# A change to a kernel

A Trainium2 kernel in raw Bass for eight cores. Each change is traced through the code before it is run; then its result is given, and at the end why.

## The inputs

From the reference program:

~~~python
kernel_name = 'mk_seq_preln_d1_jaxref_1024_ffd16d'
def setup_inputs(seed: int = 0):
    np.random.seed(seed)
    _w = jnp.asarray
    def _L0_attn_setup():
        import jax, jax.numpy as jnp
        import numpy as np
        HEADS = 16
        key = jax.random.key(seed)
        k1, k2, k3 = jax.random.split(key, 3)
        B, N, C = (4, 4096, 1024)
        x = jax.random.normal(k1, (B, N, C), dtype=jnp.float32)
        w_qkv = jax.random.normal(k2, (3 * C, C), dtype=jnp.float32) * C ** (-0.5)
        w_proj = jax.random.normal(k3, (C, C), dtype=jnp.float32) * C ** (-0.5)
        b_proj = jnp.zeros((C,), dtype=jnp.float32)
        return {'x': x, 'w_qkv': w_qkv, 'w_proj': w_proj, 'b_proj': b_proj}
    _L0_attn_in = _L0_attn_setup()
    def _L0_ffn_setup():
        import jax, jax.numpy as jnp
        import numpy as np
        B, S, D = (4, 2048, 1024)
        N_EXPERTS, EXPERT_SIZE = (16, 256)
        WIDTH = N_EXPERTS * EXPERT_SIZE
        key = jax.random.key(seed)
        k_x, k_w1, k_w2, k_g = jax.random.split(key, 4)
        x = jax.random.normal(k_x, (B, S, D), dtype=jnp.float32)
        w1 = jax.random.normal(k_w1, (D, WIDTH), dtype=jnp.float32) / np.sqrt(D).astype(np.float32)
        b1 = jnp.zeros((WIDTH,), dtype=jnp.float32)
        w2 = jax.random.normal(k_w2, (WIDTH, D), dtype=jnp.float32) / np.sqrt(WIDTH).astype(np.float32)
        b2 = jnp.zeros((D,), dtype=jnp.float32)
        return {'x': x, 'w1': w1, 'b1': b1, 'w2': w2, 'b2': b2}
    _L0_ffn_in = _L0_ffn_setup()
    _d = {
        "L0_attn_x": _L0_attn_in["x"],
        "L0_attn_w_qkv": _L0_attn_in["w_qkv"],
        "L0_attn_w_proj": _L0_attn_in["w_proj"],
        "L0_attn_b_proj": _L0_attn_in["b_proj"],
        "L0_ffn_w1": _L0_ffn_in["w1"],
        "L0_ffn_b1": _L0_ffn_in["b1"],
        "L0_ffn_w2": _L0_ffn_in["w2"],
        "L0_ffn_b2": _L0_ffn_in["b2"],
    }
    _x0 = _d["L0_attn_x"]
    _d["L0_attn_x"] = jax.random.normal(jax.random.fold_in(jax.random.key(seed), 1), (8, 4096, 1024), dtype=_x0.dtype)
    del _x0
    return _d
~~~

## The kernel

This version passes the check below. Parts that the changes do not touch are left out, as marked.

~~~python
import numpy as np
from contextlib import ExitStack
import concourse.bass as bass
import concourse.mybir as mybir
from concourse.bass_utils import run_bass_kernel_spmd
F32 = mybir.dt.float32
BF16 = mybir.dt.bfloat16
AF = mybir.ActivationFunctionType
ALU = mybir.AluOpType
B = 8
N = 4096
C = 1024
CK = C // 128
W = 4096
WK = W // 128
NB = 512
# ... lines 17 to 23 left out
KB = 1024
def gq(i, j):
    if i < 2:
        return 8 * i + j
    if i < 5:
        return 24 * i + j
    if i == 5:
        return (120, 121, 122, 123, 140, 181, 182, 183)[j]
    return 184 + j if i == 6 else 173 + j
def gkv(i, s, jt):
    if i == 0:
        return 16 + 4 * jt + s
    if i == 1:
        return 32 + 4 * s + jt
    if i < 5:
# ... lines 39 to 47 stand in the diff
    return (f + 1) // 4
def evicted_by_scalar(f):
    return f + 1 - (f + 1) // 4
def scaled_by_vector(b, c):
# ... lines 52 to 56 left out
NG = 192
NPRE = 2
def build_nc():
    nc = bass.Bass("TRN2", target_bir_lowering=False)
    xb_h = nc.dram_tensor("xb", [NBLK, 128, CK, NB], F32, kind="ExternalInput")
    wq_h = nc.dram_tensor("wq", [128, CK, C], F32, kind="ExternalInput")
    wkv_h = nc.dram_tensor("wkv", [4, 128, CK, 512], F32, kind="ExternalInput")
    wp_h = nc.dram_tensor("wp", [128, CK, C], F32, kind="ExternalInput")
# ... lines 65 to 67 left out
    w2_h = nc.dram_tensor("w2", [NQ, 128, QW, C], F32, kind="ExternalInput")
# ... lines 69 to 80 left out
    with st:
        def S(name):
            return st.enter_context(nc.semaphore(name))
        base = (nc.sbuf_base + 63) // 64 * 64
        def AT(name, shape, dt, off):
            return nc.alloc_sbuf_tensor_at(name, shape, dt, offset=base + off)
        O_W1 = 0
        O_WK = 64 * KB
        O_WV = 80 * KB
        O_WP = 96 * KB
        O_WQ = 112 * KB
        O_KV = 128 * KB
        O_XA = 144 * KB
        O_L0 = 160 * KB
        O_L1 = 168 * KB
        O_QO = 176 * KB
        O_T = 184 * KB
# ... lines 98 to 105 left out
        wq_sb = AT("wq_sb", [128, CK, C], BF16, O_WQ)
        kt = AT("kt", [128, NSUB, C], BF16, O_KV)
        vt = AT("vt", [128, NSUB, C], BF16, O_KV + 8 * KB)
        xa = AT("xa", [128, 2, CK, NB], BF16, O_XA)
        lnx0 = AT("lnx0", [128, CK, NB], BF16, O_L0)
        lnx1 = AT("lnx1", [128, CK, NB], BF16, O_L1)
        lnx7 = AT("lnx7", [128, CK, NB], BF16, O_XA + 8 * KB)
        lnx = [lnx0, lnx1, lnx0, lnx1, lnx0, lnx1, lnx0, lnx7]
        qpre = AT("qpre", [128, 2, 4, NB], BF16, O_W1)
        qlate = AT("qlate", [128, 3, 4, NB], BF16, O_WV)
        qout = AT("qout", [128, 2, 4, NB], BF16, O_QO)
        xsq = AT("xsq", [128, 2, NB], BF16, O_T)
        sumx = AT("sumx", [128, NB], F32, O_T + 2 * KB)
        sums = AT("sums", [128, NB], F32, O_T + 4 * KB)
        hl = AT("hl", [128, 4, NB], BF16, O_T + 6 * KB)
        hf = AT("hf", [128, 2, NB], BF16, O_T + 6 * KB)
        fold_a = AT("fold_a", [128, NB], F32, O_T + 8 * KB)
        var = AT("var", [128, NB], F32, O_T + 10 * KB)
        rstd = AT("rstd", [128, NB], F32, O_T + 12 * KB)
        tmp = [AT("tmp0", [128, NB], F32, O_T + 14 * KB), AT("tmp1", [128, NB], F32, O_D)]
        x0f = AT("x0f", [128, CK, NB], F32, O_W1)
        xc0 = AT("xc0", [128, CK, NB], BF16, O_W1 + 16 * KB)
        sqp = AT("sqp", [128, NPRE, CK, NB], BF16, O_W1 + 24 * KB)
# ... lines 129 to 134 stand in the diff
        w2_sb = [AT("w2_0", [128, QW, C], BF16, O_WK), AT("w2_1", [128, QW, C], BF16, O_WV),
                 AT("w2_2", [128, QW, C], BF16, O_WP), AT("w2_3", [128, QW, C], BF16, O_WQ)]
        m_raw = AT("m_raw", [128, CK, C], BF16, O_WK)
        m_sb = AT("m_sb", [128, CK, C], BF16, O_KV)
# ... lines 139 to 143 left out
        fold_b = AT("fold_b", [128, NB], F32, O_T + 2 * KB)
        tmp2v = AT("tmp2v", [128, NB], F32, O_T)
        tmp2p = AT("tmp2p", [128, NB], F32, O_T + 2 * KB)
        tmp2 = AT("tmp2", [128, 2, NB], F32, O_T + 4 * KB)
        ln2 = AT("ln2", [128, CK, NB], BF16, O_T + 8 * KB)
        dsum = AT("dsum", [128, NB], F32, O_KA)
        zt = AT("zt", [128, NB], F32, O_KA + 2 * KB)
        dhl = AT("dhl", [128, 2, NB], BF16, O_D)
        sumx2 = AT("sumx2", [128, NB], F32, O_KA)
        sums2 = AT("sums2", [128, NB], F32, O_KA + 2 * KB)
        var2 = AT("var2", [128, NB], F32, O_KA)
        rstd2 = AT("rstd2", [128, NB], F32, O_KA + 2 * KB)
# ... lines 156 to 165 left out
        PB = [st.enter_context(nc.psum_tensor(f"PB{k}", [128, 512], F32)) for k in range(8)]
        PSX = PB[6]
        PSS = PB[7]
        s_ones = S("s_ones")
        s_cst = S("s_cst")
        s_wq = [S(f"s_wq{k}") for k in range(CK)]
        s_wkv = [S(f"s_wkv{k}") for k in range(4)]
        s_w1 = S("s_w1")
        s_wp = S("s_wp")
        s_w2 = [S(f"s_w2_{k}") for k in range(NQ)]
# ... lines 176 to 181 stand in the diff
        s_xadd = S("s_xadd")
        s_shl = S("s_shl")
        s_fold = S("s_fold")
        s_fold2 = S("s_fold2")
        s_folded2 = S("s_folded2")
        s_mmst = S("s_mmst")
        s_msq = S("s_msq")
        s_rowv = S("s_rowv")
        s_rstd = S("s_rstd")
        s_rown = S("s_rown")
        s_pa1 = S("s_pa1")
        s_lnx = S("s_lnx")
        s_mmg = S("s_mmg")
        s_gev = S("s_gev")
# ... lines 196 to 243 left out
        def dve_then(inst):
            inst.then_inc(s_dve, 1)
            n_dve[0] += 1
            nc.vector.wait_ge(s_dve, n_dve[0])
        def act_then(inst):
# ... lines 249 to 254 stand in the diff
            return (None, tmp2[:, 0, :], None, tmp2[:, 1, :], None, tmp2p[:, :],
                    tmp2[:, 0, :], tmp2[:, 1, :])[c]
# ... lines 257 to 265 stand in the diff
                mm = T.matmul(PSS[:, :], onesA[:, :], sqp[:, i, c, :],
                              start=(c == 0), stop=(c == CK - 1))
                if c == CK - 1:
# ... lines 269 to 276 stand in the diff
                    T.matmul(PSS[:, :], onesA[:, :], hf[:, 1, :],
                             start=True, stop=True).then_inc(s_mmst, 1)
                    return
                T.matmul(PSX[:, :], onesA[:, :], hl[:, 0, :], start=True, stop=False)
                T.matmul(PSX[:, :], onesA[:, :], hl[:, 1, :], start=False, stop=True)
                T.matmul(PSS[:, :], onesA[:, :], hl[:, 2, :], start=True, stop=False)
                T.matmul(PSS[:, :], onesA[:, :], hl[:, 3, :],
                         start=False, stop=True).then_inc(s_mmst, 1)
            def q_first(i):
# ... lines 286 to 313 stand in the diff
                    T.wait_ge(s_lnx, 8 * i + 8)
                for jt in range(first, last):
                    g = gkv(i, s, jt)
# ... lines 317 to 323 stand in the diff
                                      start=(c == 0), stop=(c == CK - 1))
# ... lines 325 to 331 stand in the diff
                                  kt[:, s, p * 128:(p + 1) * 128],
                                  start=(n == 0 and p % 4 == 0),
                                  stop=(n == NT - 1 and p % 4 == 3), skip_group_check=True)
                mm.then_inc(s_mmctx, 1)
            def ksums():
                T.wait_ge(s_khl, 1)
                T.wait_ge(s_lnx, 8 * NBLK)
                for j in range(CK):
                    for k in range(2):
                        mm = T.matmul(PSX[:, j:j + 1], khl[:, k, j * 128:(j + 1) * 128],
# ... lines 342 to 369 left out
            def proj(b):
                for j in range(CK):
# ... lines 372 to 377 left out
                    for p in range(CK):
                        if j == 0:
                            T.wait_ge(s_qz, 8 * b + p + 1)
                        mm = T.matmul(PB[4 + j % 2][:, :], m_sb[:, p, j * 128:(j + 1) * 128],
                                      qz[:, p, :], start=(p == 0), stop=(p == CK - 1))
                    mm.then_inc(s_mmproj, 1)
            def stats2(b):
                T.wait_ge(s_shl2, b + 1)
                if b >= 1:
                    T.wait_ge(s_lnx2, 8 * b)
                    T.matmul(PSX[:, :], onesA[:, :], hf2[:, 0, :], start=True, stop=True)
# ... lines 389 to 391 left out
                T.matmul(PSX[:, :], onesA[:, :], hl2[:, 0, :], start=True, stop=False)
                T.matmul(PSX[:, :], onesA[:, :], hl2[:, 1, :], start=False, stop=True)
# ... lines 394 to 396 left out
            def ffn1_first():
                T.wait_ge(s_w1, 16 * 8)
                for c in range(CK):
# ... lines 400 to 406 stand in the diff
                            mm.then_inc(s_mmf1, 1)
            def ffn1(b, k, wl):
                n = WK * b + QW * k + wl
# ... lines 410 to 414 left out
                for c in range(CK):
                    if w == 0:
                        T.wait_ge(s_lnx2, 8 * b + c + 1)
                    mm = T.matmul(PB[n % 2][:, :], w1_sb[:, w // 4, c, (w % 4) * 128:(w % 4 + 1) * 128],
                                  ln2[:, c, :], start=(c == 0), stop=(c == CK - 1))
                mm.then_inc(s_mmf1, 1)
            def ffn2(b, k, d):
# ... lines 422 to 426 left out
                for wl in range(QW):
                    if d == 0:
                        T.wait_ge(s_hev, WK * b + QW * k + wl + 1)
                    mm = T.matmul(PB[2 + m % 2][:, :],
# ... lines 431 to 433 left out
            T.wait_ge(s_ones, 1)
            for c in range(CK):
                stats_tile(0, c)
# ... lines 437 to 442 stand in the diff
            for jt in range(4):
                for s in range(NSUB):
                    kvproj(0, s, jt, jt + 1)
                    if jt == 3 and s >= 1:
                        context(s - 1)
            for s in range(NSUB):
                kvproj(1, s, 0, 2)
                if s == 1:
                    stats(2)
                kvproj(1, s, 2, 4)
                context(NSUB + s - 1)
            for i in range(NPRE, NBLK):
# ... lines 455 to 457 left out
                elif i == 5:
                    for j in range(4):
                        qproj(5, j)
# ... lines 461 to 472 stand in the diff
                    kvproj(i, s, 3, 4)
                    context(NSUB * i + s - 1)
            qproj(7, 0)
# ... lines 476 to 495 left out
            for b in range(NBLK):
                nxt = b + 1
                for k in range(NQ):
                    for wl in range(QW):
                        if b == 0 and k == 0 and wl == 0:
                            ffn1_first()
                        elif b == 0 and k == 0 and wl < 4:
# ... lines 503 to 513 left out
        def scalar_program():
            A = nc.scalar
            def square_direct(i, c):
                if i == 0:
                    A.wait_ge(s_x0[c], 16)
# ... lines 519 to 524 stand in the diff
                if c == 0:
                    A.wait_ge(s_xa[i % 2], 16 * (i // 2))
                if c >= 2:
                    A.wait_ge(s_sadd, 7 * n + max(1, c - 2))
                elif n >= 1:
                    A.wait_ge(s_sadd, 7 * n - 1 + c)
                A.activation(xsq[:, c % 2, :], xa[:, i % 2, c, :], AF.Square).then_inc(s_sqp, 1)
            def fold_sums(i):
                n = i - NPRE
                A.wait_ge(s_xadd, 7 * n + 7)
                A.wait_ge(s_mmst, i)
                A.activation(fold_a[0:64, :], sumx[64:128, :], AF.Copy)
                A.wait_ge(s_sadd, 7 * n + 7)
                A.activation(fold_a[64:128, :], sums[0:64, :], AF.Copy).then_inc(s_fold, 1)
            def fold_sums2(b):
                A.wait_ge(s_xadd2, 7 * b + 7)
                A.activation(fold_b[0:64, :], sumx2[64:128, :], AF.Copy)
                A.wait_ge(s_sadd2, 8 * b + 8)
# ... lines 543 to 563 stand in the diff
                else:
                    if i >= 2 and j % 4 == 0:
                        A.wait_ge(s_qst[hf], 16 * (i - 1))
                    dst = qout[:, hf, j % 4, :]
                A.activation(dst, PB[gbank(g)][:, :], AF.Relu).then_inc(s_gev, 1)
            def evict_kv(i, s, jt):
                g = gkv(i, s, jt)
                n = NSUB * i + s
                A.wait_ge(s_mmg, g + 1)
                if jt == 0 and n >= NSUB:
                    A.wait_ge(s_mmctx, n - NSUB + 1)
                    A.wait_ge(s_kacc, n - NSUB + 1)
                if jt < 2:
                    A.activation(kt[:, s, jt * 512:(jt + 1) * 512], PB[gbank(g)][:, :],
                                 AF.Relu).then_inc(s_gev, 1)
                else:
                    A.activation(vt[:, s, (jt - 2) * 512:(jt - 1) * 512], PB[gbank(g)][:, :],
                                 AF.Copy).then_inc(s_gev, 1)
            def context_out():
                A.wait_ge(s_mmctx, NT)
                A.wait_ge(s_khl, 1)
                for q in range(2):
                    pv = PB[4 + q][:, :].rearrange("p (a b) -> p a b", b=128)
                    A.activation(ctxbd[0:64, 4 * q:4 * q + 4, 0:64], pv[0:64, :, 0:64], AF.Copy)
                    last = A.activation(ctxbd[64:128, 4 * q:4 * q + 4, 64:128],
                                        pv[64:128, :, 64:128], AF.Copy)
                last.then_inc(s_ctxe, 1)
            def evict_fold(f):
                A.wait_ge(s_mmfold, f + 1)
                A.activation(m_raw[:, f // 2, (f % 2) * 512:(f % 2 + 1) * 512],
                             PB[4 + f % 4][:, :], AF.Copy).then_inc(s_meva, 1)
            def zrecip(b):
# ... lines 596 to 600 left out
                A.activation(zt[:, :], PB[4][:, :], AF.Ln, bias=epsZ[:, 0:1]).then_inc(s_zln, 1)
                A.wait_ge(s_zln, b + 1)
                A.activation(zt[:, :], zt[:, :], AF.Exp, scale=-1.0).then_inc(s_z, 1)
            def square2(b, j):
# ... lines 605 to 607 left out
                A.activation(sq2[:, :], x1[b % 2][:, j, :], AF.Square).then_inc(s_sq2, 1)
            def rows2(b):
                A.wait_ge(s_mmst2, b + 1)
                A.activation(var2[:, :], PSX[:, :], AF.Square, scale=1.0 / C).then_inc(s_msq2, 1)
                A.wait_ge(s_rowv2, b + 1)
                act_then(A.activation(var2[:, :], var2[:, :], AF.Ln, bias=epsA[:, 0:1]))
                A.activation(rstd2[:, :], var2[:, :], AF.Exp, scale=-0.5).then_inc(s_rstd2, 1)
            def evict_h(b, k, wl):
# ... lines 616 to 620 left out
                A.activation(h[:, wl, :], PB[bank][:, :], AF.Relu,
                             bias=b1c[:, QW * k + wl:QW * k + wl + 1]).then_inc(s_hev, 1)
            A.wait_ge(s_ones, 1)
            A.activation(warm[:, :], epsA[:, :], AF.Ln)
            for c in range(CK):
                square_direct(0, c)
            rows(0)
# ... lines 628 to 639 stand in the diff
                    if jt == 3:
                        square(2, 2 * s)
                        square(2, 2 * s + 1)
            for s in range(NSUB):
                for jt in range(4):
                    evict_kv(1, s, jt)
                    if s == 0 and jt == 0:
                        fold_sums(2)
                    if s == 1 and jt == 1:
                        rows(2)
            for i in range(NPRE, NBLK):
                if i < 5:
                    for j in range(CK):
                        evict_q(i, j)
                        square(i + 1, j)
                elif i == 5:
                    for j in range(4):
                        evict_q(5, j)
                        square(6, j)
                elif i == 6:
                    evict_q(5, 4)
                    square(7, 5)
                    square(7, 6)
                for s in range(NSUB):
                    for jt in range(4):
# ... lines 665 to 672 stand in the diff
                            if jt < 2:
                                square(7, jt)
                            elif jt == 2:
                                square(7, 2)
# ... lines 677 to 679 left out
                        if i == 6 and s == 0 and jt == 0:
                            square(7, 7)
                        if i == 5 and s == 1 and jt == 2:
                            rows(6)
                        if i == 6 and s == 1 and jt == 1:
                            rows(7)
            evict_q(7, 0)
            context_out()
            evict_q(7, 1)
            for r in range(4):
# ... lines 690 to 692 left out
                evict_q(7, 2 + r)
# ... lines 694 to 696 left out
            evict_q(5, 5)
            evict_q(5, 6)
            evict_q(5, 7)
            evict_q(6, 0)
            for j in range(CK):
                square2(0, j)
            for j in range(1, 4):
                evict_q(6, j)
            rows2(0)
            for j in range(4, CK):
                evict_q(6, j)
            for b in range(NBLK):
                nxt = b + 1
                for k in range(NQ):
# ... lines 711 to 714 left out
                    if k == 2 and nxt < NBLK:
                        for j in range(CK):
                            square2(nxt, j)
                        fold_sums2(nxt)
# ... lines 719 to 731 stand in the diff
                for c in range(1, CK):
                    if c == 1:
                        V.tensor_tensor(sumx[:, :], xa[:, i % 2, 0, :], xa[:, i % 2, 1, :],
                                        ALU.add).then_inc(s_xadd, 1)
                        V.wait_ge(s_sqp, 8 * i + 2)
                        V.tensor_tensor(sums[:, :], xsq[:, 0, :], xsq[:, 1, :],
                                        ALU.add).then_inc(s_sadd, 1)
                        continue
                    V.wait_ge(s_xadd, 7 * n + c - 1)
                    V.tensor_tensor(sumx[:, :], sumx[:, :], xa[:, i % 2, c, :],
                                    ALU.add).then_inc(s_xadd, 1)
                    V.wait_ge(s_sqp, 8 * i + c + 1)
                    V.wait_ge(s_sadd, 7 * n + c - 1)
                    V.tensor_tensor(sums[:, :], sums[:, :], xsq[:, c % 2, :],
                                    ALU.add).then_inc(s_sadd, 1)
                V.wait_ge(s_xadd, 7 * n + 7)
                V.wait_ge(s_sadd, 7 * n + 7)
                V.wait_ge(s_mmst, i)
                if folded(i):
                    V.wait_ge(s_fold, n + 1)
                    V.tensor_tensor(sumx[0:64, :], sumx[0:64, :], fold_a[0:64, :], ALU.add)
                    dve_then(V.tensor_tensor(sums[64:128, :], sums[64:128, :], fold_a[64:128, :],
                                             ALU.add))
                    V.tensor_copy(hf[0:64, 0, :], sumx[0:64, :])
                    dve_then(V.tensor_copy(hf[64:128, 1, :], sums[64:128, :]))
                    V.tensor_tensor(hf[64:128, 0, :], sumx[0:64, :], hf[0:64, 0, :], ALU.subtract)
# ... lines 758 to 793 stand in the diff
                                ALU.mult).then_inc(s_pa1, 1)
            def apply(i):
                V.wait_ge(s_rown, i + 1)
                V.wait_ge(s_mmg, gkv(i - 2, 3, 3) + 1)
                scale(i, 0)
                for c in range(CK):
                    if c + 1 < CK:
                        scale(i, c + 1)
                    V.wait_ge(s_pa1, 8 * i + c + 1)
                    V.tensor_tensor(lnx[i][:, c, :], tmp[c % 2][:, :], PSX[:, :],
                                    ALU.add).then_inc(s_lnx, 1)
            def ksum_split():
                V.wait_ge(s_lnx, 8 * NBLK)
# ... lines 807 to 809 left out
                dve_then(V.tensor_copy(khl[:, 0, :].rearrange("p (j a) -> p j a", j=CK), kp))
# ... lines 811 to 813 left out
            def ksum_out():
                V.wait_ge(s_mmD, 1)
                V.tensor_copy(kperm[:, :], PSX[:, 0:CK]).then_inc(s_D, 1)
            def evict_fold(f):
                V.wait_ge(s_mmfold, f + 1)
                V.tensor_copy(m_raw[:, f // 2, (f % 2) * 512:(f % 2 + 1) * 512],
                              PB[4 + f % 4][:, :]).then_inc(s_mevd, 1)
            def den_sum(b, j):
                if j == 0:
# ... lines 823 to 825 left out
                    V.tensor_scalar(dsum[:, :], qz[:, 0, :], kperm[:, 0:1], None,
                                    ALU.mult).then_inc(s_dsum, 1)
                else:
                    V.wait_ge(s_dsum, 8 * b + j)
                    V.scalar_tensor_tensor(dsum[:, :], qz[:, j, :], kperm[:, j:j + 1], dsum[:, :],
                                           ALU.mult, ALU.add).then_inc(s_dsum, 1)
# ... lines 832 to 837 left out
            def qscale(b, p):
                if p == 0:
                    V.wait_ge(s_z, b + 1)
                V.tensor_tensor(qz[:, p, :], qz[:, p, :], zt[:, :], ALU.mult).then_inc(s_qz, 1)
            def sadd2(b, j):
# ... lines 843 to 845 left out
                else:
                    V.wait_ge(s_sadd2, 8 * b + j)
                    V.tensor_tensor(sums2[:, :], sums2[:, :], sq2[:, :],
                                    ALU.add).then_inc(s_sadd2, 1)
            def residual(b):
# ... lines 851 to 853 left out
                for j in range(CK):
# ... lines 855 to 857 left out
                    V.scalar_tensor_tensor(xb[:, j, :], PB[4 + j % 2][:, :], bprojc[:, j:j + 1],
                                           xb[:, j, :], ALU.add, ALU.add).then_inc(s_x1, 1)
                    if j >= 1:
                        sadd2(b, j - 1)
            def fold_add2(b):
# ... lines 863 to 866 left out
                V.tensor_tensor(sums2[64:128, :], sums2[64:128, :], fold_b[64:128, :],
                                ALU.add).then_inc(s_folded2, 1)
# ... lines 869 to 887 left out
            def row_var2(b):
                V.wait_ge(s_msq2, b + 1)
                V.scalar_tensor_tensor(var2[:, :], PSS[:, :], 1.0 / C, var2[:, :],
                                       ALU.mult, ALU.subtract).then_inc(s_rowv2, 1)
            def row_shift2(b):
                V.wait_ge(s_rstd2, b + 1)
                V.scalar_tensor_tensor(PSX[:, :], PSX[:, :], -1.0 / C, rstd2[:, :],
                                       ALU.mult, ALU.mult).then_inc(s_rown2, 1)
            def scale2(c):
# ... lines 897 to 900 left out
                V.tensor_tensor(tmp2v[:, :], x1[0][:, c, :], rstd2[:, :],
                                ALU.mult).then_inc(s_pmv, 1)
            def shift2(b, c):
# ... lines 904 to 913 left out
                V.tensor_tensor(ln2[:, c, :], src, PSX[:, :], ALU.add).then_inc(s_lnx2, 1)
            def output(b, k, d):
# ... lines 916 to 918 left out
                if k == 0:
                    V.scalar_tensor_tensor(xb[:, d, :], PB[2 + m % 2][:, :], b2c[:, d:d + 1],
                                           xb[:, d, :], ALU.add, ALU.add).then_inc(s_oev, 1)
                else:
                    V.wait_ge(s_oev, m - 7)
                    V.tensor_tensor(xb[:, d, :], xb[:, d, :], PB[2 + m % 2][:, :],
                                    ALU.add).then_inc(s_oev, 1)
            V.memset(onesA[:, :], 1.0)
            V.memset(bones[:, :], 0.0)
# ... lines 928 to 941 stand in the diff
            for r in range(4):
                den_sum(0, 2 * r)
                den_sum(0, 2 * r + 1)
# ... lines 945 to 992 left out
        def gpsimd_program():
            G = nc.gpsimd
            def background(n):
                if n < 8:
                    G.dma_start(w1_sb[:, n, :, :], w1_d[n, :, :, :]).then_inc(s_w1, 16)
                else:
                    k = n - 8
                    G.dma_start(wp_sb[:, 4 * k:4 * k + 4, :],
# ... lines 1001 to 1007 stand in the diff
                    G.wait_ge(s_kacc, n)
                    G.tensor_tensor(kacc[:, :], kacc[:, :], kt[:, s, :],
                                    ALU.add).then_inc(s_kacc, 1)
            def xsum2(b):
                xb = x1[b % 2]
                G.wait_ge(s_qz, 8 * b + 8)
                G.wait_ge(s_x1, 8 * b + 2)
                G.tensor_tensor(sumx2[:, :], xb[:, 0, :], xb[:, 1, :],
                                ALU.add).then_inc(s_xadd2, 1)
                for j in range(2, CK):
                    G.wait_ge(s_x1, 8 * b + j + 1)
                    G.wait_ge(s_xadd2, 7 * b + j - 1)
                    G.tensor_tensor(sumx2[:, :], sumx2[:, :], xb[:, j, :],
                                    ALU.add).then_inc(s_xadd2, 1)
            def scale2(b, c):
                if scaled_by_vector(b, c):
                    return
                if c <= 1:
                    G.wait_ge(s_rstd2, b + 1)
                if c < 2 or b == 0:
                    G.wait_ge(s_mmst2, b + 1)
                if b == 0 and c >= 6:
                    G.wait_ge(s_lnx2, (2, 4)[c - 6])
                elif b >= 1 and c >= 2:
                    G.wait_ge(s_lnx2, 8 * b + c - 1)
                G.tensor_tensor(scaled(b, c), x1[b % 2][:, c, :], rstd2[:, :],
                                ALU.mult).then_inc(s_pm, 1)
# ... lines 1035 to 1043 stand in the diff
            for i in range(NBLK):
                if i + 2 < NBLK:
                    if i >= 1:
                        G.wait_ge(s_lnx, 8 * (i + 1))
                    if i == 1:
                        G.wait_ge(s_qpre[0], 16)
                        G.wait_ge(s_qpre[1], 16)
                    G.dma_start(xa[:, i % 2, :, :], xb_d[i + 2, :, :, :]).then_inc(s_xa[i % 2], 16)
# ... lines 1052 to 1056 left out
            G.wait_ge(s_m, 16 * CK)
            G.dma_start(w2_sb[0][:, :, :], w2_d[0, :, :, :]).then_inc(s_w2[0], 16)
            G.dma_start(w2_sb[2][:, :, :], w2_d[2, :, :, :]).then_inc(s_w2[2], 16)
# ... lines 1060 to 1062 left out
            for k in range(3):
                G.wait_ge(s_qlate[k], 16)
            G.dma_start(w2_sb[1][:, :, :], w2_d[1, :, :, :]).then_inc(s_w2[1], 16)
            G.wait_ge(s_mmg, NG)
            G.wait_ge(s_q, 32)
            G.dma_start(w2_sb[3][:, :, :], w2_d[3, :, :, :]).then_inc(s_w2[3], 16)
            for b in range(1, NBLK):
                xsum2(b)
                for c in range(CK):
                    scale2(b, c)
# ... lines 1073 to 1079 stand in the diff
                    src, done = qlate[:, 2 * i + hf - 13, :, :], s_qlate[2 * i + hf - 13]
                else:
                    src, done = qout[:, hf, :, :], s_qst[hf]
                Y.dma_start(qsc_d[i, :, 4 * hf:4 * hf + 4, :], src).then_inc(done, 16)
            def load_q(b):
                if b == 1:
                    Y.wait_ge(s_qpre[0], 16)
                    Y.wait_ge(s_qpre[1], 16)
                elif b < 6:
                    Y.wait_ge(s_qst[0], 16 * max(b, 1))
                    Y.wait_ge(s_qst[1], 16 * max(b, 1))
                elif b == 6:
                    Y.wait_ge(s_qst[0], 16 * 6)
                    Y.wait_ge(s_qlate[0], 16)
                else:
                    Y.wait_ge(s_qlate[1], 16)
                    Y.wait_ge(s_qlate[2], 16)
                Y.dma_start(qz[:, :, :], qsc_d[b, :, :, :]).then_inc(s_q, 16)
            def move_m(p):
                Y.wait_ge(s_meva, evicted_by_scalar(2 * p + 1))
                if 2 * p + 1 >= 3:
                    Y.wait_ge(s_mevd, evicted_by_vector(2 * p + 1))
                if p == 0:
                    Y.wait_ge(s_kacc, NT)
                Y.dma_start(m_sb[16 * p:16 * (p + 1), :, :], m_raw[:, p, :]).then_inc(s_m, 16)
            def load_x(b):
                Y.dma_start(x1[b % 2][:, :, :],
# ... lines 1107 to 1112 stand in the diff
            for k in range(16):
                Y.dma_start(bones[8 * k:8 * k + 8, 8 * k:8 * k + 8],
                            onesA[8 * k:8 * k + 8, 0:8]).then_inc(s_bones, 16)
            for i in range(5):
# ... lines 1117 to 1119 left out
            Y.wait_ge(s_lnx, 8 * NBLK)
            load_q(0)
            Y.dma_start(x1[0][:, 0:4, :], xb_d[0, :, 0:4, :]).then_inc(s_xb[0], 16)
            for p in range(CK):
                move_m(p)
            Y.wait_ge(s_mmg, gq(7, 7) + 1)
            for k in range(2):
                Y.dma_start(x1[0][:, 4 + 2 * k:6 + 2 * k, :],
                            xb_d[0, :, 4 + 2 * k:6 + 2 * k, :]).then_inc(s_xb_hi[k], 16)
            store_q(7, 0)
            store_q(7, 1)
# ... lines 1131 to 1137 stand in the diff
                if b + 1 < NBLK:
                    Y.wait_ge(s_lnx2, 8 * (b + 1))
                    load_q(b + 1)
                if b == 0:
                    load_x(1)
                for hf in range(4):
                    if b == NBLK - 1 and hf == 3:
                        for d in (6, 7):
                            Y.wait_ge(s_oev, WK * b + 3 * QW + d + 1)
                            Y.dma_start(outb_d[b, :, d, :],
                                        x1[b % 2][:, d, :]).then_inc(s_ost[b % 2], 16)
                        continue
                    Y.wait_ge(s_oev, WK * b + 3 * QW + 2 * hf + 2)
                    Y.dma_start(outb_d[b, :, 2 * hf:2 * hf + 2, :],
                                x1[b % 2][:, 2 * hf:2 * hf + 2, :]).then_inc(s_ost[b % 2], 16)
                if b + 2 < NBLK:
                    Y.wait_ge(s_ost[b % 2], 64 * (b // 2 + 1))
                    load_x(b + 2)
            Y.wait_ge(s_ost[0], 64 * NBLK // 2)
            Y.wait_ge(s_ost[1], 64 * NBLK // 2 + 16)
# ... lines 1158 to 1200 left out
~~~

## The check

Each version is built for the chip and then run in the instruction-level simulator with its race detector on. The run must end, and the outputs must be finite and agree with the reference within bounds. A version can fail by a data race, a semaphore race, a deadlock, NaN or inf, wrong values, a read of memory that it has not written, or a refusal by the build. The simulator fills memory that was never written with NaN and refuses most reads of bytes that still belong to an earlier tile.

## Change 1, to the kernel above

~~~diff
--- before.py
+++ after.py
@@ -39,9 +39,9 @@
         return 24 * i + 8 + 4 * s + jt
     return (124, 141, 157)[i - 5] + 4 * s + jt
 def gbank(g):
-    return g % 8 if g < 16 else g % 4
-def gfree(g):
-    return g - 7 if g < 20 else g - 3
+    return g % 6 if g < 16 else g % 4
+def gprev(g):
+    return g - 6 if g < 16 else g - 4
 def fold_by_vector(f):
     return f % 4 == 3
 def evicted_by_vector(f):
@@ -129,6 +129,10 @@
         tmpp = AT("tmpp", [128, 3, NB], F32, O_W1 + 40 * KB)
         nm0 = AT("nm0", [128, NB], F32, O_W1 + 46 * KB)
         x1f = AT("x1f", [128, CK, NB], F32, O_W1 + 48 * KB)
+        xm = AT("xm", [128, 2, CK, NB], BF16, O_WP)
+        rstd1 = AT("rstd1", [128, NB], F32, O_W1 + 16 * KB)
+        nmean = AT("nmean", [128, NB], F32, O_W1 + 20 * KB)
+        nm1 = AT("nm1", [128, NB], F32, O_W1 + 18 * KB)
         kacc = AT("kacc", [128, C], F32, O_KA)
         khl = AT("khl", [128, 2, C], BF16, O_T + 8 * KB)
         ctxbd = AT("ctxbd", [128, CK, 128], BF16, O_T + 12 * KB)
@@ -176,6 +180,11 @@
         s_x0 = [S(f"s_x0_{k}") for k in range(CK)]
         s_x1f = [S(f"s_x1f_{k}") for k in range(CK)]
         s_cast = S("s_cast")
+        s_cast1 = S("s_cast1")
+        s_xm = S("s_xm")
+        s_nmean = S("s_nmean")
+        s_qev = S("s_qev")
+        s_hi7 = S("s_hi7")
         s_xa = [S("s_xa0"), S("s_xa1")]
         s_sqp = S("s_sqp")
         s_sadd = S("s_sadd")
@@ -249,6 +258,11 @@
             inst.then_inc(s_act, 1)
             n_act[0] += 1
             nc.scalar.wait_ge(s_act, n_act[0])
+        def wait_evicted(engine, g):
+            if g < 16:
+                engine.wait_ge(s_qev, g + 1)
+            else:
+                engine.wait_ge(s_gev, g - 15)
         def scaled(b, c):
             if b >= 1:
                 return tmp2[:, c % 2, :]
@@ -257,9 +271,11 @@
         def tensor_program():
             T = nc.tensor
             def stats_tile(i, c):
-                if i >= 1:
-                    T.wait_ge(s_rown, i)
-                T.wait_ge(s_cast, 8 * i + c + 1)
+                if i == 0:
+                    T.wait_ge(s_cast, c + 1)
+                else:
+                    T.wait_ge(s_rown, 1)
+                    T.wait_ge(s_cast1, c + 1)
                 T.matmul(PSX[:, :], onesA[:, :], xc0[:, c, :] if i == 0 else xa[:, 1, c, :],
                          start=(c == 0), stop=(c == CK - 1))
                 T.wait_ge(s_sqp, 8 * i + c + 1)
@@ -269,8 +285,6 @@
                     mm.then_inc(s_mmst, 1)
             def stats(i):
                 T.wait_ge(s_shl, i - NPRE + 1)
-                if i == NPRE:
-                    T.wait_ge(s_gev, 16)
                 T.wait_ge(s_lnx, 8 * i)
                 if folded(i):
                     T.matmul(PSX[:, :], onesA[:, :], hf[:, 0, :], start=True, stop=True)
@@ -286,28 +300,23 @@
                 for c in range(CK):
                     if i == 0:
                         T.wait_ge(s_wq[c], 16)
-                    T.wait_ge(s_lnx, 8 * i + c + 1)
+                    T.wait_ge(s_xm, 8 * i + c + 1)
                     for j in range(6):
                         g = gq(i, j)
                         if c == 0 and i == 1:
-                            T.wait_ge(s_gev, gfree(g))
+                            wait_evicted(T, gprev(g))
                         mm = T.matmul(PB[gbank(g)][:, :], wq_sb[:, c, j * 128:(j + 1) * 128],
-                                      lnx[i][:, c, :], start=(c == 0), stop=(c == CK - 1))
+                                      xm[:, i, c, :], start=(c == 0), stop=(c == CK - 1))
                         if c == CK - 1:
                             mm.then_inc(s_mmg, 1)
-                    if i == 0 and 1 <= c < 5:
-                        stats_tile(1, 2 * c - 2)
-                        stats_tile(1, 2 * c - 1)
             def qproj(i, j):
                 g = gq(i, j)
-                T.wait_ge(s_lnx, 8 * i + 8)
-                if i == 0:
-                    T.wait_ge(s_rown, 2)
-                else:
-                    T.wait_ge(s_gev, gfree(g))
+                T.wait_ge(s_xm if i < NPRE else s_lnx, 8 * i + 8)
+                wait_evicted(T, gprev(g))
                 for c in range(CK):
                     mm = T.matmul(PB[gbank(g)][:, :], wq_sb[:, c, j * 128:(j + 1) * 128],
-                                  lnx[i][:, c, :], start=(c == 0), stop=(c == CK - 1))
+                                  xm[:, i, c, :] if i < NPRE else lnx[i][:, c, :],
+                                  start=(c == 0), stop=(c == CK - 1))
                 mm.then_inc(s_mmg, 1)
             def kvproj(i, s, first, last):
                 if s == 0 and first == 0:
@@ -317,7 +326,7 @@
                     wkv = wk_sb if jt < 2 else wv_sb
                     if i == 0 and s == 0:
                         T.wait_ge(s_wkv[jt], 16)
-                    T.wait_ge(s_gev, gfree(g))
+                    wait_evicted(T, gprev(g))
                     for c in range(CK):
                         mm = T.matmul(PB[gbank(g)][:, :], lnx[i][:, c, s * 128:(s + 1) * 128],
                                       wkv[:, jt % 2, c, :],
@@ -325,7 +334,9 @@
                     mm.then_inc(s_mmg, 1)
             def context(n):
                 i, s = n // NSUB, n % NSUB
-                T.wait_ge(s_gev, gkv(i, s, 3) + 1)
+                if n == 0:
+                    wait_evicted(T, 15)
+                wait_evicted(T, gkv(i, s, 3))
                 for p in range(CK):
                     mm = T.matmul(PB[4 + p // 4][:, (p % 4) * 128:(p % 4 + 1) * 128],
                                   vt[:, s, p * 128:(p + 1) * 128],
@@ -400,7 +411,7 @@
                     T.wait_ge(s_lnx2, c + 1)
                     for w in range(4):
                         if c == 0:
-                            T.wait_ge(s_gev, NG - 3 + w)
+                            T.wait_ge(s_gev, NG - 19 + w)
                         mm = T.matmul(PB[w][:, :], w1_sb[:, w // 4, c, (w % 4) * 128:(w % 4 + 1) * 128],
                                       ln2[:, c, :], start=(c == 0), stop=(c == CK - 1))
                         if c == CK - 1:
@@ -437,6 +448,8 @@
             q_first(0)
             qproj(0, 6)
             qproj(0, 7)
+            for c in range(CK):
+                stats_tile(1, c)
             q_first(1)
             qproj(1, 6)
             qproj(1, 7)
@@ -461,12 +474,9 @@
                 elif i == 6:
                     qproj(5, 4)
                 for s in range(NSUB):
-                    kvproj(i, s, 0, 1)
-                    if i < 5 and s == 1:
+                    kvproj(i, s, 0, 2)
+                    if (i < 5 or i == 6) and s == 1:
                         stats(i + 1)
-                    kvproj(i, s, 1, 2)
-                    if i == 6 and s == 1:
-                        stats(7)
                     kvproj(i, s, 2, 3)
                     if i == 5 and s == 1:
                         stats(6)
@@ -519,6 +529,7 @@
                     A.activation(sqp[:, 0, c, :], x0f[:, c, :], AF.Square).then_inc(s_sqp, 1)
                 else:
                     A.wait_ge(s_x1f[c], 16)
+                    A.activation(xa[:, 1, c, :], x1f[:, c, :], AF.Copy).then_inc(s_cast1, 1)
                     A.activation(sqp[:, 1, c, :], x1f[:, c, :], AF.Square).then_inc(s_sqp, 1)
             def square(i, c):
                 n = i - NPRE
@@ -543,21 +554,31 @@
                 A.activation(fold_b[64:128, :], sums2[0:64, :], AF.Copy).then_inc(s_fold2, 1)
             def rows(i):
                 A.wait_ge(s_mmst, i + 1)
-                if i >= 1:
+                if i == 1:
+                    A.wait_ge(s_rstd, 1)
+                if i < NPRE:
+                    A.wait_ge(s_nmean, i + 1)
+                    A.activation(var[:, :], nmean[:, :], AF.Square).then_inc(s_msq, 1)
+                else:
                     A.wait_ge(s_lnx, 8 * i)
-                A.activation(var[:, :], PSX[:, :], AF.Square, scale=1.0 / C).then_inc(s_msq, 1)
+                    A.activation(var[:, :], PSX[:, :], AF.Square,
+                                 scale=1.0 / C).then_inc(s_msq, 1)
                 A.wait_ge(s_rowv, i + 1)
                 act_then(A.activation(var[:, :], var[:, :], AF.Ln, bias=epsA[:, 0:1]))
-                A.activation(rstd[:, :], var[:, :], AF.Exp, scale=-0.5).then_inc(s_rstd, 1)
+                A.activation(rstd1[:, :] if i == 1 else rstd[:, :], var[:, :], AF.Exp,
+                             scale=-0.5).then_inc(s_rstd, 1)
+            def split_hi7():
+                n = 7 - NPRE
+                A.wait_ge(s_mmst, 7)
+                A.wait_ge(s_xadd, 7 * n + 7)
+                A.activation(hl[:, 0, :], sumx[:, :], AF.Copy)
+                A.wait_ge(s_sadd, 7 * n + 7)
+                A.activation(hl[:, 2, :], sums[:, :], AF.Copy).then_inc(s_hi7, 1)
             def evict_q(i, j):
                 g = gq(i, j)
                 hf = j // 4
                 A.wait_ge(s_mmg, g + 1)
-                if i == 1:
-                    if j == 0:
-                        A.wait_ge(s_lnx, 8)
-                    dst = qpre[:, hf, j % 4, :]
-                elif 2 * i + hf >= 13:
+                if 2 * i + hf >= 13:
                     if (i, j) == (7, 0):
                         A.wait_ge(s_mmg, gkv(7, 3, 3) + 1)
                     dst = qlate[:, 2 * i + hf - 13, j % 4, :]
@@ -628,12 +649,6 @@
             for c in range(CK):
                 square_direct(1, c)
             rows(1)
-            for j in range(6):
-                evict_q(0, j)
-            evict_q(0, 6)
-            evict_q(0, 7)
-            for j in range(CK):
-                evict_q(1, j)
             for jt in range(4):
                 for s in range(NSUB):
                     evict_kv(0, s, jt)
@@ -665,8 +680,10 @@
                         evict_kv(i, s, jt)
                         if i < 5 and s == 0 and jt == 0:
                             fold_sums(i + 1)
-                        if i < 5 and s == 1 and jt == 0:
+                        if i < 5 and s == 1 and jt == 1:
                             rows(i + 1)
+                        if i == 6 and s == 1 and jt == 0:
+                            split_hi7()
                         if i == 5 and s == 0:
                             square(6, 4 + jt)
                         if i == 5 and s == 3:
@@ -719,13 +736,25 @@
                         rows2(nxt)
         def vector_program():
             V = nc.vector
-            def cast(i, c):
-                if i == 0:
-                    V.wait_ge(s_x0[c], 16)
-                    V.tensor_copy(xc0[:, c, :], x0f[:, c, :]).then_inc(s_cast, 1)
-                else:
-                    V.wait_ge(s_x1f[c], 16)
-                    V.tensor_copy(xa[:, 1, c, :], x1f[:, c, :]).then_inc(s_cast, 1)
+            def cast(c):
+                V.wait_ge(s_x0[c], 16)
+                V.tensor_copy(xc0[:, c, :], x0f[:, c, :]).then_inc(s_cast, 1)
+            def center(i, c):
+                V.wait_ge((s_x0 if i == 0 else s_x1f)[c], 16)
+                V.wait_ge(s_nmean, i + 1)
+                V.tensor_tensor(xm[:, i, c, :], x0f[:, c, :] if i == 0 else x1f[:, c, :],
+                                nmean[:, :], ALU.add).then_inc(s_xm, 1)
+            def evict_q(i, j):
+                g = gq(i, j)
+                V.wait_ge(s_mmg, g + 1)
+                if j == 0:
+                    V.wait_ge(s_rstd, i + 1)
+                    if i == 1:
+                        V.wait_ge(s_lnx, CK)
+                        V.wait_ge(s_xm, CK)
+                V.scalar_tensor_tensor((qout if i == 0 else qpre)[:, j // 4, j % 4, :],
+                                       PB[gbank(g)][:, :], 0.0, rstd[:, :] if i == 0 else rstd1[:, :],
+                                       ALU.max, ALU.mult).then_inc(s_qev, 1)
             def sums_of(i):
                 n = i - NPRE
                 V.wait_ge(s_xa[i % 2], 16 * (i // 2))
@@ -758,36 +787,61 @@
                     V.tensor_tensor(hf[0:64, 1, :], sums[64:128, :], hf[64:128, 1, :],
                                     ALU.subtract).then_inc(s_shl, 1)
                     return
-                V.tensor_copy(hl[:, 0, :], sumx[:, :])
-                dve_then(V.tensor_copy(hl[:, 2, :], sums[:, :]))
+                if i == 7:
+                    V.wait_ge(s_hi7, 1)
+                else:
+                    V.tensor_copy(hl[:, 0, :], sumx[:, :])
+                    dve_then(V.tensor_copy(hl[:, 2, :], sums[:, :]))
                 V.tensor_tensor(hl[:, 1, :], sumx[:, :], hl[:, 0, :], ALU.subtract)
                 V.tensor_tensor(hl[:, 3, :], sums[:, :], hl[:, 2, :],
                                 ALU.subtract).then_inc(s_shl, 1)
-            def rows(i):
+            def row_var(i):
                 V.wait_ge(s_msq, i + 1)
                 V.scalar_tensor_tensor(var[:, :], PSS[:, :], 1.0 / C, var[:, :],
                                        ALU.mult, ALU.subtract).then_inc(s_rowv, 1)
+            def mean(i):
+                V.wait_ge(s_mmst, i + 1)
+                if i == 1:
+                    V.wait_ge(s_xm, CK)
+                    V.wait_ge(s_rown, 1)
+                V.tensor_scalar(nmean[:, :], PSX[:, :], -1.0 / C, None,
+                                ALU.mult).then_inc(s_nmean, 1)
+            def row_shift(i):
                 V.wait_ge(s_rstd, i + 1)
-                V.scalar_tensor_tensor(nm0[:, :] if i < NPRE else PSX[:, :], PSX[:, :], -1.0 / C,
-                                       rstd[:, :], ALU.mult, ALU.mult).then_inc(s_rown, 1)
+                if i < NPRE:
+                    V.tensor_tensor(nm0[:, :] if i == 0 else nm1[:, :], nmean[:, :],
+                                    rstd[:, :] if i == 0 else rstd1[:, :],
+                                    ALU.mult).then_inc(s_rown, 1)
+                else:
+                    V.scalar_tensor_tensor(PSX[:, :], PSX[:, :], -1.0 / C, rstd[:, :],
+                                           ALU.mult, ALU.mult).then_inc(s_rown, 1)
             def scale_direct(i, c):
                 if c >= 3 or i >= 1:
                     V.wait_ge(s_lnx, 8 * i + c - 2)
                 V.tensor_tensor(tmpp[:, c % 3, :], x0f[:, c, :] if i == 0 else x1f[:, c, :],
-                                rstd[:, :], ALU.mult).then_inc(s_pa1, 1)
+                                rstd[:, :] if i == 0 else rstd1[:, :],
+                                ALU.mult).then_inc(s_pa1, 1)
             def shift_direct(i, c):
                 V.wait_ge(s_pa1, 8 * i + c + 1)
-                V.tensor_tensor(lnx[i][:, c, :], tmpp[:, c % 3, :], nm0[:, :],
+                V.tensor_tensor(lnx[i][:, c, :], tmpp[:, c % 3, :],
+                                nm0[:, :] if i == 0 else nm1[:, :],
                                 ALU.add).then_inc(s_lnx, 1)
-            def apply_direct(i):
-                scale_direct(i, 0)
-                V.wait_ge(s_rown, i + 1)
-                for c in range(CK):
+            def apply_direct(i, first, last):
+                if first == 0:
+                    scale_direct(i, 0)
+                    V.wait_ge(s_rown, i + 1)
+                for c in range(first, last):
                     if c + 1 < CK:
                         scale_direct(i, c + 1)
                     shift_direct(i, c)
-                    if i == 0:
-                        cast(1, c)
+            def center_and_rows(i):
+                mean(i)
+                for c in range(CK):
+                    center(i, c)
+                    if c == 1:
+                        row_var(i)
+                    if c == 5:
+                        row_shift(i)
             def scale(i, c):
                 V.wait_ge(s_lnx, 8 * i + c - 1)
                 V.tensor_tensor(tmp[c % 2][:, :], xa[:, i % 2, c, :], rstd[:, :],
@@ -928,14 +982,24 @@
             V.memset(epsZ[:, :], EPS_Z)
             V.memset(epsA[:, :], EPS_LN).then_inc(s_ones, 1)
             for c in range(CK):
-                cast(0, c)
-            rows(0)
-            apply_direct(0)
-            rows(1)
-            apply_direct(1)
+                cast(c)
+            center_and_rows(0)
+            apply_direct(0, 0, 4)
+            for j in range(6):
+                evict_q(0, j)
+            apply_direct(0, 4, 5)
+            evict_q(0, 6)
+            apply_direct(0, 5, 6)
+            evict_q(0, 7)
+            center_and_rows(1)
+            apply_direct(0, 6, CK)
+            for j in range(CK):
+                evict_q(1, j)
+            apply_direct(1, 0, CK)
             for i in range(NPRE, NBLK):
                 sums_of(i)
-                rows(i)
+                row_var(i)
+                row_shift(i)
                 apply(i)
             ksum_split()
             ksum_out()
@@ -1001,7 +1065,7 @@
                                 wp_d[:, 4 * k:4 * k + 4, :]).then_inc(s_wp, 16)
             def ksum(n):
                 i, s = n // NSUB, n % NSUB
-                G.wait_ge(s_gev, gkv(i, s, 1) + 1)
+                wait_evicted(G, gkv(i, s, 1))
                 if n == 0:
                     G.tensor_copy(kacc[:, :], kt[:, s, :]).then_inc(s_kacc, 1)
                 else:
@@ -1035,9 +1099,10 @@
             G.dma_start(bprojc[:, :], bprojc_h.ap()).then_inc(s_cst, 16)
             G.dma_start(b1c[:, :], b1c_h.ap()).then_inc(s_cst, 16)
             G.dma_start(b2c[:, :], b2c_h.ap()).then_inc(s_cst, 16)
-            G.wait_ge(s_x1f[0], 16)
+            G.wait_ge(s_x0[5], 16)
             for c in range(CK):
                 G.dma_start(wq_sb[:, c, :], wq_d[:, c, :]).then_inc(s_wq[c], 16)
+            G.wait_ge(s_x1f[5], 16)
             for jt in range(4):
                 G.dma_start((wk_sb if jt < 2 else wv_sb)[:, jt % 2, :, :],
                             wkv_d[jt, :, :, :]).then_inc(s_wkv[jt], 16)
@@ -1073,7 +1138,7 @@
         def sync_program():
             Y = nc.sync
             def store_q(i, hf):
-                Y.wait_ge(s_gev, gq(i, 4 * hf + 3) + 1)
+                wait_evicted(Y, gq(i, 4 * hf + 3))
                 if i == 1:
                     src, done = qpre[:, hf, :, :], s_qpre[hf]
                 elif 2 * i + hf >= 13:
@@ -1107,6 +1172,7 @@
                             xb_d[b, :, :, :]).then_inc(s_xb[b % 2], 16)
             for c in range(CK):
                 Y.dma_start(x0f[:, c, :], xb_d[0, :, c, :]).then_inc(s_x0[c], 16)
+            Y.wait_ge(s_wq[5], 16)
             for c in range(CK):
                 Y.dma_start(x1f[:, c, :], xb_d[1, :, c, :]).then_inc(s_x1f[c], 16)
             Y.wait_ge(s_ones, 1)
@@ -1131,7 +1197,7 @@
             store_q(5, 1)
             store_q(6, 0)
             store_q(6, 1)
-            Y.wait_ge(s_gev, NG)
+            Y.wait_ge(s_gev, NG - 16)
             Y.wait_ge(s_qst[0], 16 * 6)
             Y.wait_ge(s_qst[1], 16 * 5)
             for b in range(NBLK):
~~~

### Trace

1. Hunks in order.
- `gbank` becomes g%6 below 16; `gprev` replaces `gfree`.
- New tensors: `xm` (16 KB at O_WP), `rstd1`, `nm1`, `nmean` (O_W1+16, +18, +20 KB).
- Five semaphores; `wait_evicted` uses `s_qev` below g=16, else `s_gev` at g-15.
- `stats_tile`: tile 1 waits `s_cast1`. `stats`: the `s_gev` 16 wait goes.
- `q_first`, `qproj`: tiles 0, 1 read `xm`. `kvproj`, `context`, `ffn1_first`: new eviction waits.
- PE order: `stats_tile(1,*)` after `qproj(0,7)`; `stats(i+1)` one group later.
- ScalarE: casts into `xa[:,1]`; `rows` squares `nmean`, writes `rstd1`; `split_hi7` writes `hl`; loses 16 evictions.
- VectorE: `center`, `mean`, `evict_q`, `row_shift`, split `apply_direct`, new order.
- GpSimd, Sync: `ksum` and `store_q` waits, DMA gates, `NG - 16`.

2. Does `gprev(g)` name the previous user of the bank? g=0..5 use banks 0..5; 6→0, 7→1, 8..11→2..5, 12→0, 13→1, 14→2, 15→3. Below 16, g-6 has the same residue mod 6. Across the seam: 16 (bank 0) waits for 12, 17 (bank 1) for 13, 18 (bank 2) for 14, 19 (bank 3) for 15. g=20 waits `s_gev` ≥ 1, the eviction of 16. `context(0)` writes PB[4], PB[5], last read by evictions 10 and 11, and waits `s_qev` ≥ 16. Every reuse is guarded.

3. Counts. `s_gev` now ends at 192-16 = 176. `ffn1_first` waits 173+w, at most 176; Sync waits 176. `ksum(0)`: g=20, value 5, against 21 before, the same shift of 16. `store_q(1,1)`: g=15, `s_qev` 16, the final value. Waits on `s_gev` in left-out lines cannot be checked.

4. PSX/PSS. `stats_tile(1,0)` waits `s_rown` ≥ 1. `row_shift(0)` issues after `center` waited `s_nmean` 1 (PSX read complete) and after `s_rstd` 1, which follows `s_rowv` 1 (PSS read complete). ScalarE no longer reads PSX for i<2. The removed wait in `stats(2)` guarded Q groups in banks 6 and 7, which g%6 never reaches; `s_lnx` ≥ 16 follows `s_rown` 2 and so covers `mean(1)` and `row_var(1)`.

5. Aliases over `xc0` (O_W1+16..24 KB). `mean(0)` writes `nmean` after `s_mmst` ≥ 1, attached to the last PSS matmul. The Trainium skill ("PSUM — Partial Sum Buffer") states that matmuls complete in program order, so all `xc0` reads are over. `rstd1` and `nm1` are written later still, each before its first read: `s_rstd` 2 in `row_shift(1)`, `s_rown` 2 in `apply_direct(1,0,8)`. `mean(1)` overwrites `nmean`; its readers are `center(0,*)` (`s_xm` 8), `row_shift(0)` (`s_rown` 1) and the ScalarE square (`s_msq` 1, waited in `row_var(0)`). All three are behind it.

6. `qpre` over `x0f` (0..8 KB). `evict_q(1,0)` waits `s_lnx` 8, which follows every `scale_direct(0,c)` through `s_pa1`, and `s_xm` 8 for `center`. `cast` and `square_direct(0)` lie behind `s_mmst` 1.

7. `xm` shares O_WP with the `wp_sb` load; `w1_sb` loads cover `rstd1`. The `background` calls are left out. The printed GpSimd loop waits at i=1 for `s_lnx` 16 and both `s_qpre`, which follow `s_qev` 16 and `s_mmg` 16, the last `xm` read. Any load issued from that point on is ordered; the printed lines show no earlier one.

8. `var` and `rstd`. `rows(1)` waits `s_rstd` 1, so the Exp that read `var` is done. `rows(2)` overwrites `rstd`, now also read by `evict_q(0,*)`. It waits `s_mmst` 3, and `stats(2)` sits on PE after the `s_qev` 16 wait of `context(0)`. Ordered through that chain.

9. `tmpp` slots. Tile 0: scale 3 waits `s_lnx` 1, scale 5 waits 3, scale 7 waits 5, each the shift that read slot c%3. Does `scale_direct(1,0)` clash, waiting only 6 while slot 0 was read by shift 6 (value 7)? `evict_q(1,0)` stands earlier on VectorE with `V.wait_ge(s_lnx, CK)`, value 8, which settles it. `x1f` reads follow the `s_x1f[c]` waits in `center(1,c)`.

10. Start-up liveness. DMAs chain x0f → (`s_x0[5]`) wq → (`s_wq[5]`) x1f → (`s_x1f[5]`) wkv, with no cycle. PE: stats 0 gives `s_mmst` 1; VectorE `mean(0)`, centers, `row_var(0)` and `row_shift(0)` alternate with `rows(0)`. `q_first(0)` needs `s_xm` 8. `qproj(0,6)` needs `s_qev` 1, given after `apply_direct(0,0,4)`. `stats_tile(1)` needs `s_cast1` and `s_sqp`, which ScalarE gives after `rows(0)`. `q_first(1)` needs `s_qev` 3..8, all before `center_and_rows(1)`. `qproj(1,6)` needs 9, from `evict_q(1,0)` at `s_mmg` 9. `kvproj(1)` needs `s_lnx` 16, which depends on no `s_mmg` count above 16. `xa[:,1]` is reloaded at i=1 after `s_lnx` 16, past its matmul reads.

11. Moved `stats(i+1)`. For i=2: PE issues it after g = gkv(2,1,1) = 61; ScalarE calls `rows(3)` after evicting 61. `s_mmst` 4 needs `s_shl` 2, from `sums_of(3)`, which waits for `fold_sums(3)` at s=0. Group 62 waits for eviction 58, already done. i=4 repeats this; `stats(7)` keeps its place.

12. `split_hi7`, n=5: waits `s_mmst` 7, `s_xadd` 42, `s_sadd` 42. `square(7,7)` is issued at s=0, jt=0, earlier. `sums_of(7)` follows `apply(6)`, which needs `rows(6)` from i=5. PE needs nothing from ScalarE beyond evictions already made to reach `stats(7)`. `s_mmst` 7 closes the earlier readers of `hl` and of `fold_a` (the bytes of `hl[:,2:4]`). VectorE reads both halves after `s_hi7` 1. That increment sits on the second copy only; the Trainium skill calls the ScalarE queue strict FIFO, and if that did not extend to completion, `hl[:,0]` would be a possible weak point. `folded` is left out.

13. Operands and values. `evict_q` on VectorE has one PSUM tensor input, `rstd` in SBUF, and a bf16 SBUF output. `mean` reads PSUM and writes fp32 SBUF. Tokens lie on the free axis of the Q banks and of `rstd`, and rstd > 0, so max(W·(x-mean), 0)·rstd equals the earlier Relu of the projected normalised input. var = PSS/C - nmean², shift = nmean·rstd. `xm` is rounded to bf16 as `lnx` was. All new tensors lie inside existing offsets.

14. Weighing. No printed line gives a certain fault. What remains possible, in order: the `wp_sb` load against `xm` or a stale `s_gev` constant in left-out lines, then the single increment in `split_hi7`. The riskiest new access is the VectorE write of `qpre` over `x0f`, closed by `V.wait_ge(s_lnx, CK)` and `V.wait_ge(s_xm, CK)`. The version is expected to pass.

Verdict before the run: it passes the check (chance of passing: 77 in 100).

### Result

The version passed the check. It also gave the right result on a Trainium2 chip.

## Why change 1 passed

A near version failed with a data race:

~~~text
PsumBankConflict: PSUM bank conflict (core 0): DVE READ(PB6) and the earlier Activation READ(PB6) both use PSUM bank 6, partitions 0-31, and nothing orders them: the earlier instruction is Activation instruction #10 and engine DVE is only synchronized with Activation instructions through #9.
Prior Instruction I-8019 : ACT Activation out=[dt.float32@var_63_set:[[512, 128], [1, 512]]] in=[dt.float32@PB6_set:[[512, 128], [1, 512]], 0, 0.0009765625, 0] func=ActivationFunctionType.Square  update:S[s_msq]++1
[cut]
~~~

From that version to this one (the hunks that bear on the fault; 2 others are left out):

~~~diff
--- before.py
+++ after.py
@@ -132,4 +132,5 @@
         xm = AT("xm", [128, 2, CK, NB], BF16, O_WP)
         rstd1 = AT("rstd1", [128, NB], F32, O_W1 + 16 * KB)
+        nmean = AT("nmean", [128, NB], F32, O_W1 + 20 * KB)
         nm1 = AT("nm1", [128, NB], F32, O_W1 + 18 * KB)
         kacc = AT("kacc", [128, C], F32, O_KA)
@@ -556,7 +557,11 @@
                 if i == 1:
                     A.wait_ge(s_rstd, 1)
-                if i >= NPRE:
+                if i < NPRE:
+                    A.wait_ge(s_nmean, i + 1)
+                    A.activation(var[:, :], nmean[:, :], AF.Square).then_inc(s_msq, 1)
+                else:
                     A.wait_ge(s_lnx, 8 * i)
-                A.activation(var[:, :], PSX[:, :], AF.Square, scale=1.0 / C).then_inc(s_msq, 1)
+                    A.activation(var[:, :], PSX[:, :], AF.Square,
+                                 scale=1.0 / C).then_inc(s_msq, 1)
                 A.wait_ge(s_rowv, i + 1)
                 act_then(A.activation(var[:, :], var[:, :], AF.Ln, bias=epsA[:, 0:1]))
@@ -737,9 +742,7 @@
             def center(i, c):
                 V.wait_ge((s_x0 if i == 0 else s_x1f)[c], 16)
-                if c == 0:
-                    V.wait_ge(s_mmst, i + 1)
-                V.scalar_tensor_tensor(xm[:, i, c, :], PSX[:, :], -1.0 / C,
-                                       x0f[:, c, :] if i == 0 else x1f[:, c, :],
-                                       ALU.mult, ALU.add).then_inc(s_xm, 1)
+                V.wait_ge(s_nmean, i + 1)
+                V.tensor_tensor(xm[:, i, c, :], x0f[:, c, :] if i == 0 else x1f[:, c, :],
+                                nmean[:, :], ALU.add).then_inc(s_xm, 1)
             def evict_q(i, j):
                 g = gq(i, j)
@@ -797,10 +800,20 @@
                 V.scalar_tensor_tensor(var[:, :], PSS[:, :], 1.0 / C, var[:, :],
                                        ALU.mult, ALU.subtract).then_inc(s_rowv, 1)
+            def mean(i):
+                V.wait_ge(s_mmst, i + 1)
+                if i == 1:
+                    V.wait_ge(s_xm, CK)
+                    V.wait_ge(s_rown, 1)
+                V.tensor_scalar(nmean[:, :], PSX[:, :], -1.0 / C, None,
+                                ALU.mult).then_inc(s_nmean, 1)
             def row_shift(i):
-                dst = (nm0[:, :], nm1[:, :])[i] if i < NPRE else PSX[:, :]
                 V.wait_ge(s_rstd, i + 1)
-                V.scalar_tensor_tensor(dst, PSX[:, :], -1.0 / C,
-                                       rstd1[:, :] if i == 1 else rstd[:, :],
-                                       ALU.mult, ALU.mult).then_inc(s_rown, 1)
+                if i < NPRE:
+                    V.tensor_tensor(nm0[:, :] if i == 0 else nm1[:, :], nmean[:, :],
+                                    rstd[:, :] if i == 0 else rstd1[:, :],
+                                    ALU.mult).then_inc(s_rown, 1)
+                else:
+                    V.scalar_tensor_tensor(PSX[:, :], PSX[:, :], -1.0 / C, rstd[:, :],
+                                           ALU.mult, ALU.mult).then_inc(s_rown, 1)
             def scale_direct(i, c):
                 if c >= 3 or i >= 1:
@@ -823,4 +836,5 @@
                     shift_direct(i, c)
             def center_and_rows(i):
+                mean(i)
                 for c in range(CK):
                     center(i, c)
~~~

The weak place was PSX, which is `PB[6]`, once centering needed the mean for tiles 0 and 1. In the near version ScalarE's `A.activation(var[:, :], PSX[:, :], AF.Square, scale=1.0 / C)` and VectorE's `center`, reading `PSX[:, :]`, were both released by `s_mmst` ≥ i+1, and nothing ordered one after the other. The message names the ScalarE side: I-8019, Square of PB6, scale 0.0009765625 = 1/1024. It gives the other side only as DVE READ(PB6), likely `center(0, 0)`.

The rule, in the message and in the Trainium skill ("PSUM — Partial Sum Buffer"), which agree: two engines on one bank and quadrant at once collide, even when both only read.

In this version `mean(i)` is the single PSX reader for i < NPRE. ScalarE does `A.wait_ge(s_nmean, i + 1)` and squares `nmean` in SBUF; `center` and `row_shift` read `nmean` too. For i ≥ NPRE both engines still read PSX, as in the original kernel; there `V.wait_ge(s_rstd, i + 1)` puts `row_shift` after the Square.

Before `stats_tile(1, 0)` overwrites PSX it waits for `s_rown` ≥ 1, which follows `mean(0)` through `s_nmean` and `s_rstd`.

The trace in hindsight. Step 4 decided it: ScalarE no longer reads PSX for i<2 and PSX overwrites are ordered, though it never stated that two readers of one bank collide. Step 7 (`background` calls), step 3 (unseen `s_gev` waits) and step 12 (`folded`) rested on left-out lines. The pass settles for the checker the `wp_sb` load against `xm`, a stale `s_gev` constant and the single `s_hi7` increment; the chip run gave right values but does not prove the completion order of the two `split_hi7` copies.

To carry over. When a change gives a PSUM tile a new reader on VectorE while ScalarE already reads it, check that a semaphore orders the two reads, since a shared wait on the matmul does not. Here one engine copied the value to SBUF and the other read that copy after a wait.
